# A change to a kernel

A Trainium2 kernel in raw Bass. Each change is traced through the code before it is run; then its result is given, and at the end why.

## The inputs

From the reference program:

~~~python
kernel_name = 'mk_conv_seq_d1_conv_nchw128_r4_c9ecd3'
~~~

The reference program's inputs, by name, type and shape:

~~~text
x: float32 [4, 32, 64, 64]
L0_conv_ln1_g: float32 [32]
L0_conv_ln1_b: float32 [32]
L0_conv_qkv_w: float32 [96, 32]
L0_conv_qkv_b: float32 [96]
L0_conv_rpb: float32 [225, 4]
L0_conv_proj_w: float32 [32, 32]
L0_conv_proj_b: float32 [32]
L0_conv_ln2_g: float32 [32]
L0_conv_ln2_b: float32 [32]
L0_conv_fc1_w: float32 [128, 32]
L0_conv_fc1_b: float32 [128]
L0_conv_fc2_w: float32 [32, 128]
L0_conv_fc2_b: float32 [32]
~~~

## The kernel

This version passes the check below.

~~~python
from contextlib import ExitStack
import concourse.bass as bass
from concourse import mybir
def swin_block_kernel(nc, x, ln1_g, ln1_b, qkv_w, qkv_b, rpb, proj_w, proj_b,
                      ln2_g, ln2_b, fc1_w, fc1_b, fc2_w, fc2_b, out):
    fp32 = mybir.dt.float32
    ALU, ACT, AX = mybir.AluOpType, mybir.ActivationFunctionType, mybir.AxisListType
    B, C, H, W = x.shape
    WS = 8
    NT = WS * WS
    NH = rpb.shape[1]
    HD = C // NH
    G = B
    NW = W // WS
    TC = WS * W
    NCH = H // WS
    HID = fc1_w.shape[0]
    SIDE = 2 * WS - 1
    NU = 8 * NCH
    NSB = 6
    x_v = x.rearrange("b c h w -> (b c) (h w)")
    out_v = out.rearrange("b c h w -> (b c) (h w)")
    ctx = ExitStack()
    with ctx:
        def sb(name, shape, dt=fp32):
            return ctx.enter_context(nc.sbuf_tensor(name, shape, dt))
        def sem(name):
            return ctx.enter_context(nc.semaphore(name))
        x_sb = sb("x_sb", [128, NCH, TC])
        x1_sb = sb("x1_sb", [128, NCH, TC])
        h2_sb = sb("h2_sb", [128, NCH, TC])
        y_sb = sb("y_sb", [128, NCH, TC])
        hid = sb("hid", [128, 2, G, TC])
        sq1 = sb("sq1", [128, TC])
        rstd1 = sb("rstd1", [128, TC])
        sq2 = sb("sq2", [128, TC])
        rstd2 = sb("rstd2", [128, TC])
        h1 = sb("h1", [128, 2, NW, NT])
        q_sb = sb("q_sb", [128, 2, TC])
        k_sb = sb("k_sb", [128, TC])
        k_m = sb("k_m", [128, 2, NH, TC])
        v_blk = sb("v_blk", [128, 2, NW * G, 64])
        s_sb = sb("s_sb", [128, NSB, 2, NH, NT])
        mx = sb("mx", [128, 4, 2 * NH])
        pt = sb("pt", [128, 8, 2, 2, 128])
        den = sb("den", [128, 2, 256])
        att = sb("att", [128, TC])
        ident = sb("ident", [128, 128])
        bmask = sb("bmask", [128, G, C])
        mean_m = sb("mean_m", [128, 128])
        cent_m = sb("cent_m", [128, 128])
        ones_h = sb("ones_h", [128, 2, 32])
        eps = sb("eps", [128, 1])
        sel = sb("sel", [128, G, NH])
        hmask = sb("hmask", [128, NH])
        raw_b = sb("raw_b", [NT, WS, WS * NH])
        bias_t = sb("bias_t", [128, NH, NT])
        vec_r = sb("vec_r", [9, C])
        vec_x = sb("vec_x", [9, G, C])
        vec = sb("vec", [128, 9])
        fc1_bc = sb("fc1_bc", [HID, 1])
        w_nat = sb("w_nat", [3 * C, C])
        w_rep = sb("w_rep", [3 * C, G, C])
        p_nat = sb("p_nat", [C, C])
        p_rep = sb("p_rep", [C, G, C])
        f1_nat = sb("f1_nat", [HID, C])
        f1_rep = sb("f1_rep", [HID, G, C])
        f2_nat = sb("f2_nat", [C, HID])
        raw_w = sb("raw_w", [128, 3, G, C])
        wqk = sb("wqk", [128, 2, 128])
        wv = sb("wv", [128, 2, G * 2, HD])
        wp = sb("wp", [128, G, C])
        f1_t = sb("f1_t", [128, HID])
        f1_s = sb("f1_s", [128, HID])
        f2_st = sb("f2_st", [HID, C])
        bq = sb("bq", [128, 4])
        fb1 = sb("fb1", [HID, 1])
        ps = ctx.enter_context(nc.psum_tensor("ps", [128, 8, TC], fp32))
        S_PS = [ps[:, 0, :], ps[:, 1, :]]
        T_PS = [ps[:, 2, :], ps[:, 3, :]]
        FA, FB = ps[:, 4, :], ps[:, 5, :]
        O_PS, D_PS = ps[:, 6, :], ps[:, 7, :]
        x_in = [sem(f"x_in{c}") for c in range(NCH)]
        w_in, late_in, bias_in = sem("w_in"), sem("late_in"), sem("bias_in")
        ident_ready, sel_ready, hmask_ready = sem("ident_ready"), sem("sel_ready"), sem("hmask_ready")
        const_ready, blank_v = sem("const_ready"), sem("blank_v")
        rep_ready, late_rep_ready = sem("rep_ready"), sem("late_rep_ready")
        setup_t, setup_v, setup_b = sem("setup_t"), sem("setup_v"), sem("setup_b")
        weights_ready, late_ready = sem("weights_ready"), sem("late_ready")
        centered1, squared1, var1_ready = sem("centered1"), sem("squared1"), sem("var1_ready")
        log1, rstd1_ready, h1_ready = sem("log1"), sem("rstd1_ready"), sem("h1_ready")
        q_ready, k_ready, q_copied, k_copied = sem("q_ready"), sem("k_ready"), sem("q_copied"), sem("k_copied")
        k_masked, v_ready, v_copied = sem("k_masked"), sem("v_ready"), sem("v_copied")
        scored, biased, maxed, shifted = sem("scored"), sem("biased"), sem("maxed"), sem("shifted")
        turned, expd = sem("turned"), sem("expd")
        attended, summed = sem("attended"), sem("summed")
        den_log, den_ready, divided = sem("den_log"), sem("den_ready"), sem("divided")
        projected, x1_ready = sem("projected"), sem("x1_ready")
        centered2, squared2, var2_ready = sem("centered2"), sem("squared2"), sem("var2_ready")
        log2, rstd2_ready, h2_ready = sem("log2"), sem("rstd2_ready"), sem("h2_ready")
        hidden_ready, gelu_ready, down_ready, y_ready = sem("hidden_ready"), sem("gelu_ready"), sem("down_ready"), sem("y_ready")
        stored = sem("stored")
        block = ctx.enter_context(nc.Block())
        def there(c):
            return 0 <= c < NCH
        def unit(c, r, u):
            return 8 * c + 2 * r + u
        @block.sync
        def _(sp):
            def load_x(c):
                sp.dma_start(x_sb[:, c, :], x_v[:, TC * c:TC * (c + 1)]).then_inc(x_in[c], 16)
            def load_vector(row, vector, landed):
                n = vector.shape[0] // C
                sp.dma_start(vec_r[row:row + n, :], vector.rearrange("(n c) -> n c", c=C)).then_inc(landed, 16)
            load_x(0)
            load_vector(2, qkv_b, w_in)
            load_x(1)
            sp.dma_start(p_nat[:, :], proj_w).then_inc(late_in, 16)
            sp.dma_start(f1_nat[:, :], fc1_w).then_inc(late_in, 16)
            sp.dma_start(f2_nat[:, :], fc2_w).then_inc(late_in, 16)
            for row, vector in ((5, proj_b), (6, ln2_g), (7, ln2_b), (8, fc2_b)):
                load_vector(row, vector, late_in)
            sp.dma_start(fc1_bc[:, :], fc1_b.rearrange("(p o) -> p o", o=1)).then_inc(late_in, 16)
            for c in range(2, NCH):
                load_x(c)
            for c in range(NCH):
                sp.wait_ge(y_ready, c + 1)
                sp.dma_start(out_v[:, TC * c:TC * (c + 1)], y_sb[:, c, :]).then_inc(stored, 16)
            sp.wait_ge(stored, 16 * NCH)
        @block.gpsimd
        def _(pool):
            pool.memset(ident[:, :], 0.0).then_inc(ident_ready, 1)
            pool.wait_ge(ident_ready, 1)
            pool.affine_select(out=ident[:, :], in_=ident[:, :], compare_op=ALU.not_equal, fill=1.0,
                               base=0, pattern=[[-1, 128]], channel_multiplier=1).then_inc(ident_ready, 1)
            pool.memset(sel[:, :, :], 1.0).then_inc(sel_ready, 1)
            pool.wait_ge(sel_ready, 1)
            pool.affine_select(out=sel[:, :, :], in_=sel[:, :, :], compare_op=ALU.is_ge, fill=0.0,
                               base=0, pattern=[[-C, G], [-HD, NH]], channel_multiplier=1).then_inc(sel_ready, 1)
            pool.wait_ge(sel_ready, 2)
            pool.affine_select(out=sel[:, :, :], in_=sel[:, :, :], compare_op=ALU.is_ge, fill=0.0,
                               base=HD - 1, pattern=[[C, G], [HD, NH]], channel_multiplier=-1).then_inc(sel_ready, 1)
            for ny in range(WS):
                pool.dma_start(raw_b[WS * ny:WS * (ny + 1), :, :],
                               bass.AP(rpb.tensor, rpb.offset + ny * SIDE * NH,
                                       [[NH, WS], [SIDE * NH, WS], [1, WS * NH]])).then_inc(bias_in, 16)
            pool.wait_ge(hmask_ready, 1)
            def mask_keys(f):
                pool.wait_ge(k_copied, f + 1)
                if f >= 2:
                    pool.wait_ge(scored, 8 * (f - 1))
                for h in range(NH):
                    ins = pool.tensor_scalar(k_m[:, f % 2, h, :], k_sb[:, :], hmask[:, h:h + 1], 1.0,
                                             ALU.mult, ALU.mult)
                ins.then_inc(k_masked, 1)
            def subtract_max(c, r, u):
                n = unit(c, r, u)
                pool.wait_ge(maxed, n + 1)
                tile = s_sb[:, n % NSB, :, :, :].rearrange("p a h m -> p (a h) m")
                pool.tensor_tensor(tile, tile, mx[:, n % 4, :].unsqueeze(2).to_broadcast([128, 2 * NH, NT]),
                                   ALU.subtract).then_inc(shifted, 1)
            for c in range(-1, NCH):
                f = c + 1
                for r in range(3):
                    if there(c):
                        subtract_max(c, r, 0)
                        subtract_max(c, r, 1)
                if there(f):
                    mask_keys(f)
                if there(c):
                    subtract_max(c, 3, 0)
                    subtract_max(c, 3, 1)
        @block.scalar
        def _(act):
            act.dma_start(w_nat[:, :], qkv_w).then_inc(w_in, 16)
            act.dma_start(vec_r[0:1, :], ln1_g.rearrange("(n c) -> n c", c=C)).then_inc(w_in, 16)
            act.dma_start(vec_r[1:2, :], ln1_b.rearrange("(n c) -> n c", c=C)).then_inc(w_in, 16)
            act.preload_act_table_set("natural_log_exp_and_others")
            act.wait_ge(const_ready, 1)
            def exp_unit(c, r, u):
                n = unit(c, r, u)
                act.wait_ge(turned, n + 1)
                if n >= 8:
                    act.wait_ge(attended, n // 4 - 1)
                    act.wait_ge(summed, n // 4 - 1)
                act.activation(pt[:, n % 8, :, :, :], T_PS[u].rearrange("p (a k n) -> p a k n", a=2, k=2),
                               ACT.Exp).then_inc(expd, 1)
            def square1(f):
                act.wait_ge(centered1, f + 1)
                if f >= 1:
                    act.wait_ge(var1_ready, f)
                act.activation(sq1[:, :], FA, ACT.Square).then_inc(squared1, 1)
            def inv_std1(f):
                act.wait_ge(var1_ready, f + 1)
                if f >= 1:
                    act.wait_ge(h1_ready, f)
                act.activation(rstd1[:, :], FB, ACT.Ln, bias=eps[:, :]).then_inc(log1, 1)
                act.wait_ge(log1, f + 1)
                act.activation(rstd1[:, :], rstd1[:, :], ACT.Exp, scale=-0.5).then_inc(rstd1_ready, 1)
            def copy_qk(f):
                if f == 0:
                    act.wait_ge(weights_ready, 1)
                act.wait_ge(k_ready, f + 1)
                if f >= 1:
                    act.wait_ge(k_masked, f)
                act.activation(k_sb[:, :], FB, ACT.Identity, bias=bq[:, 1:2]).then_inc(k_copied, 1)
                act.wait_ge(q_ready, f + 1)
                if f >= 2:
                    act.wait_ge(scored, 8 * (f - 1))
                act.activation(q_sb[:, f % 2, :], FA, ACT.Identity, bias=bq[:, 0:1], scale=HD ** -0.5)\
                   .then_inc(q_copied, 1)
            def copy_v(f):
                act.wait_ge(v_ready, f + 1)
                if f == 0:
                    act.wait_ge(blank_v, 1)
                if f >= 2:
                    act.wait_ge(attended, 2 * (f - 1))
                for hh in range(2):
                    r = slice(NT * hh, NT * (hh + 1))
                    dst = v_blk[r, f % 2, :, 16:48].rearrange("p w (k e) -> p w k e", e=16)
                    dst = dst[:, :, ::-1, HD * hh:HD * (hh + 1)]
                    src = FA[r].rearrange("p (w k d) -> p w k d", k=2, d=HD)
                    ins = act.activation(dst, src, ACT.Copy)
                ins.then_inc(v_copied, 1)
            def inv_den(c, t):
                n = 2 * c + t
                act.wait_ge(summed, n + 1)
                if n >= 2:
                    act.wait_ge(divided, n - 1)
                act.activation(den[:, t, :], D_PS[:, 256 * t:256 * (t + 1)], ACT.Ln).then_inc(den_log, 1)
                act.wait_ge(den_log, n + 1)
                act.activation(den[:, t, :], den[:, t, :], ACT.Exp, scale=-1.0).then_inc(den_ready, 1)
            def square2(p):
                act.wait_ge(centered2, p + 1)
                if p >= 1:
                    act.wait_ge(var2_ready, p)
                act.activation(sq2[:, :], D_PS, ACT.Square).then_inc(squared2, 1)
            def inv_std2(p):
                act.wait_ge(var2_ready, p + 1)
                if p >= 1:
                    act.wait_ge(h2_ready, p)
                act.activation(rstd2[:, :], O_PS, ACT.Ln, bias=eps[:, :]).then_inc(log2, 1)
                act.wait_ge(log2, p + 1)
                act.activation(rstd2[:, :], rstd2[:, :], ACT.Exp, scale=-0.5).then_inc(rstd2_ready, 1)
            for c in range(-1, NCH + 1):
                f, p = c + 1, c - 1
                if there(p):
                    exp_unit(p, 3, 0)
                    exp_unit(p, 3, 1)
                if there(f):
                    square1(f)
                if there(p):
                    inv_den(p, 1)
                if there(c):
                    exp_unit(c, 0, 0)
                    exp_unit(c, 0, 1)
                if there(f):
                    inv_std1(f)
                if there(c):
                    exp_unit(c, 1, 0)
                    exp_unit(c, 1, 1)
                if there(p):
                    square2(p)
                if there(f):
                    copy_qk(f)
                if there(p):
                    inv_std2(p)
                if there(c):
                    exp_unit(c, 2, 0)
                    exp_unit(c, 2, 1)
                if there(f):
                    copy_v(f)
                if there(c):
                    inv_den(c, 0)
            act.preload_act_table_set("gelu_and_others")
            act.wait_ge(late_ready, 1)
            for c in range(NCH):
                for g in range(G):
                    act.wait_ge(hidden_ready, 4 * c + g + 1)
                    if c >= 2:
                        act.wait_ge(down_ready, c - 1)
                    act.activation(hid[:, c % 2, g, :], ps[:, 4 * (c % 2) + g, :], ACT.Gelu, bias=fb1[:, :])\
                       .then_inc(gelu_ready, 1)
        @block.vector
        def _(dve):
            dve.memset(eps[:, :], 1e-5)
            dve.memset(ones_h[:, :, :], 0.0)
            dve.memset(bmask[:, :, :], 0.0).then_inc(setup_v, 1)
            dve.wait_ge(setup_v, 1)
            for g in range(G):
                dve.memset(bmask[C * g:C * (g + 1), g, :], 1.0)
            for hh in range(2):
                for hp in range(2):
                    h = 2 * hp + hh
                    ins = dve.memset(ones_h[NT * hh:NT * (hh + 1), hp, HD * h:HD * (h + 1)], 1.0)
            ins.then_inc(setup_v, 1)
            dve.wait_ge(setup_v, 2)
            bm = bmask[:, :, :].rearrange("p g c -> p (g c)")
            dve.tensor_scalar(mean_m[:, :], bm, 1.0 / C, None, ALU.mult).then_inc(setup_v, 1)
            dve.wait_ge(setup_v, 3)
            dve.wait_ge(ident_ready, 2)
            dve.tensor_tensor(cent_m[:, :], ident[:, :], mean_m[:, :], ALU.subtract).then_inc(const_ready, 1)
            dve.memset(v_blk[:, :, :, :], 0.0).then_inc(blank_v, 1)
            dve.wait_ge(sel_ready, 3)
            dve.reduce_sum(hmask[:, :], sel[:, :, :].rearrange("p g h -> p h g"), AX.X).then_inc(hmask_ready, 1)
            def bcast(ap, n):
                return ap.unsqueeze(1).to_broadcast([n, G, C])
            dve.wait_ge(w_in, 16 * 4)
            dve.tensor_copy(w_rep[:, :, :], bcast(w_nat[:, :], 3 * C))
            dve.tensor_copy(vec_x[0:5, :, :], bcast(vec_r[0:5, :], 5)).then_inc(rep_ready, 1)
            def set_up_weights():
                dve.wait_ge(setup_t, 1)
                dve.tensor_copy(vec[:, 0:5], T_PS[0][:, 0:5])
                for s in range(3):
                    ins = dve.tensor_tensor(raw_w[:, s, :, :], bcast(T_PS[0][:, 128 + C * s:128 + C * (s + 1)], 128),
                                            bmask[:, :, :], ALU.mult)
                ins.then_inc(setup_b, 1)
                dve.wait_ge(setup_b, 1)
                raw = raw_w[:, :, :, :].rearrange("p s g c -> p s (g c)")
                dve.tensor_scalar(wqk[:, :, :], raw[:, 0:2, :], vec[:, 0:1], None, ALU.mult)
                dve.tensor_scalar(wv[:, :, :, :].rearrange("p v k d -> p k v d"),
                                  raw[:, 2, :].rearrange("p (k v d) -> p k v d", v=2, d=HD), vec[:, 0:1], None,
                                  ALU.mult).then_inc(setup_b, 1)
                dve.wait_ge(setup_t, 2)
                dve.tensor_scalar(bq[:, 0:1], T_PS[1][:, 0:1], vec[:, 2:3], HD ** -0.5, ALU.add, ALU.mult)
                dve.tensor_scalar(bq[:, 1:2], T_PS[1][:, 1:2], vec[:, 3:4], None, ALU.add)
                dve.tensor_scalar(bq[:, 2:3], T_PS[1][:, 2:3], vec[:, 4:5], None, ALU.add).then_inc(weights_ready, 1)
            def set_up_late():
                dve.wait_ge(bias_in, 16 * WS)
                table = raw_b[:, :, :].rearrange("p y (x h) -> p h (y x)", h=NH)
                for ab in range(2):
                    dve.tensor_copy(bias_t[NT * ab:NT * (ab + 1), :, :], table[:, :, ::-1])
                dve.wait_ge(late_in, 16 * 8)
                dve.tensor_copy(p_rep[:, :, :], bcast(p_nat[:, :], C))
                dve.tensor_copy(f1_rep[:, :, :], bcast(f1_nat[:, :], HID))
                dve.tensor_copy(vec_x[:, :, :], bcast(vec_r[:, :], 9)).then_inc(late_rep_ready, 1)
                dve.wait_ge(setup_t, 3)
                dve.tensor_copy(vec[:, 5:9], O_PS[:, 5:9])
                dve.tensor_tensor(wp[:, :, :], bcast(O_PS[:, 32:64], 128), bmask[:, :, :], ALU.mult)
                dve.tensor_copy(f1_t[:, :], O_PS[:, 128:256])
                dve.tensor_copy(f2_st[:, :], O_PS[:, 64:96]).then_inc(setup_b, 1)
                dve.wait_ge(setup_b, 3)
                dve.tensor_scalar(f1_s[:, :], f1_t[:, :], vec[:, 6:7], None, ALU.mult)
                dve.wait_ge(setup_t, 4)
                dve.tensor_scalar(fb1[:, :], D_PS[:, 1:2], fc1_bc[:, :], None, ALU.add)
                dve.tensor_scalar(bq[:, 3:4], D_PS[:, 0:1], vec[:, 5:6], None, ALU.add).then_inc(late_ready, 1)
                dve.wait_ge(late_ready, 1)
            def add_bias(c, r, u):
                n = unit(c, r, u)
                dve.wait_ge(scored, n + 1)
                if n >= NSB:
                    dve.wait_ge(turned, n - NSB + 1)
                dve.tensor_tensor(s_sb[:, n % NSB, :, :, :].rearrange("p a h m -> p a (h m)"),
                                  S_PS[u].rearrange("p (a k) -> p a k", a=2),
                                  bias_t[:, :, :].rearrange("p h m -> p (h m)").unsqueeze(1)
                                  .to_broadcast([128, 2, NH * NT]), ALU.add).then_inc(biased, 1)
            def find_max(c, r, u):
                n = unit(c, r, u)
                dve.wait_ge(biased, n + 1)
                if n >= 4:
                    dve.wait_ge(shifted, n - 3)
                dve.reduce_max(mx[:, n % 4, :], s_sb[:, n % NSB, :, :, :].rearrange("p a h m -> p (a h) m"), AX.X)\
                   .then_inc(maxed, 1)
            def norm1(f):
                dve.wait_ge(rstd1_ready, f + 1)
                if f >= 2:
                    dve.wait_ge(v_ready, f - 1)
                dve.tensor_tensor(h1[:, f % 2, :, :].rearrange("p w (i j) -> p w i j", i=WS),
                                  FA.rearrange("p (i w j) -> p w i j", i=WS, j=WS),
                                  rstd1[:, :].rearrange("p (i w j) -> p w i j", i=WS, j=WS),
                                  ALU.mult).then_inc(h1_ready, 1)
            def divide(c, t):
                n = 2 * c + t
                dve.wait_ge(attended, n + 1)
                dve.wait_ge(den_ready, n + 1)
                if t == 0 and c >= 1:
                    dve.wait_ge(projected, c)
                dst = att[:, :].rearrange("p (i w j) -> p w i j", i=WS, j=WS)[:, 4 * t:4 * (t + 1)]
                dve.tensor_tensor(dst, O_PS[:, 256 * t:256 * (t + 1)].rearrange("p (w i j) -> p w i j", w=4, i=WS),
                                  den[:, t, :].rearrange("p (w i j) -> p w i j", w=4, i=WS),
                                  ALU.mult).then_inc(divided, 1)
            def residual(p):
                dve.wait_ge(projected, p + 1)
                dve.scalar_tensor_tensor(out=x1_sb[:, p, :], in0=O_PS, scalar=bq[:, 3:4], in1=x_sb[:, p, :],
                                         op0=ALU.add, op1=ALU.add).then_inc(x1_ready, 1)
            def norm2(p):
                dve.wait_ge(rstd2_ready, p + 1)
                dve.tensor_tensor(h2_sb[:, p, :], D_PS, rstd2[:, :], ALU.mult).then_inc(h2_ready, 1)
            set_up_weights()
            for c in range(-1, NCH + 1):
                f, p = c + 1, c - 1
                if there(p):
                    divide(p, 0)
                if there(c):
                    add_bias(c, 0, 0)
                    find_max(c, 0, 0)
                    add_bias(c, 0, 1)
                    find_max(c, 0, 1)
                    add_bias(c, 1, 0)
                    find_max(c, 1, 0)
                if there(p):
                    divide(p, 1)
                if there(c):
                    add_bias(c, 1, 1)
                    find_max(c, 1, 1)
                if there(p):
                    residual(p)
                if there(c):
                    add_bias(c, 2, 0)
                if there(f):
                    norm1(f)
                if there(c):
                    find_max(c, 2, 0)
                    add_bias(c, 2, 1)
                    find_max(c, 2, 1)
                    add_bias(c, 3, 0)
                    find_max(c, 3, 0)
                if there(p):
                    norm2(p)
                if there(c):
                    add_bias(c, 3, 1)
                    find_max(c, 3, 1)
                if c == -1:
                    set_up_late()
            for c in range(NCH):
                dve.wait_ge(down_ready, c + 1)
                dve.scalar_tensor_tensor(out=y_sb[:, c, :], in0=ps[:, 4 * (c % 2), :], scalar=vec[:, 8:9],
                                         in1=x1_sb[:, c, :], op0=ALU.add, op1=ALU.add).then_inc(y_ready, 1)
        @block.tensor
        def _(pe):
            def set_up_weights():
                pe.wait_ge(rep_ready, 1)
                pe.transpose(T_PS[0][:, 0:5], vec_x[0:5, :, :].rearrange("p g c -> p (g c)"), ident[0:5, 0:5])
                pe.transpose(T_PS[0][:, 128:128 + 3 * C], w_rep[:, :, :].rearrange("p g c -> p (g c)"),
                             ident[0:3 * C, 0:3 * C]).then_inc(setup_t, 1)
            def set_up_biases():
                pe.wait_ge(setup_b, 1)
                for s in range(3):
                    ins = pe.matmul(T_PS[1][:, s:s + 1], raw_w[:, s, :, :].rearrange("p g c -> p (g c)"), vec[:, 1:2],
                                    start=True, stop=True)
                ins.then_inc(setup_t, 1)
            def set_up_late():
                pe.wait_ge(late_rep_ready, 1)
                pe.transpose(O_PS[:, 0:9], vec_x[:, :, :].rearrange("p g c -> p (g c)"), ident[0:9, 0:9])
                pe.transpose(O_PS[:, 32:64], p_rep[:, :, :].rearrange("p g c -> p (g c)"), ident[0:C, 0:C])
                pe.transpose(O_PS[:, 64:96], f2_nat[:, :], ident[0:C, 0:C])
                pe.transpose(O_PS[:, 128:256], f1_rep[:, :, :].rearrange("p g c -> p (g c)"), ident[:, :])\
                  .then_inc(setup_t, 1)
                pe.wait_ge(setup_b, 3)
                pe.wait_ge(weights_ready, 1)
                pe.matmul(D_PS[:, 0:1], wp[:, :, :].rearrange("p g c -> p (g c)"), bq[:, 2:3], start=True, stop=True)
                pe.matmul(D_PS[:, 1:2], f1_t[0:C, :], vec[0:C, 7:8], start=True, stop=True).then_inc(setup_t, 1)
            def center1(f):
                pe.wait_ge(x_in[f], 16)
                if f >= 1:
                    pe.wait_ge(v_copied, f)
                pe.matmul(FA, cent_m[:, :], x_sb[:, f, :], start=True, stop=True).then_inc(centered1, 1)
            def variance1(f):
                pe.wait_ge(squared1, f + 1)
                if f >= 1:
                    pe.wait_ge(k_copied, f)
                pe.matmul(FB, mean_m[:, :], sq1[:, :], start=True, stop=True).then_inc(var1_ready, 1)
            def make_qk(f):
                pe.wait_ge(h1_ready, f + 1)
                if f == 0:
                    pe.wait_ge(setup_b, 2)
                h = h1[:, f % 2, :, :].rearrange("p w n -> p (w n)")
                pe.matmul(FB, wqk[:, 1, :], h, start=True, stop=True).then_inc(k_ready, 1)
                pe.matmul(FA, wqk[:, 0, :], h, start=True, stop=True).then_inc(q_ready, 1)
            def make_v(f):
                pe.wait_ge(q_copied, f + 1)
                for w in range(NW):
                    for hh in range(2):
                        ins = pe.matmul(FA[NT * hh:NT * (hh + 1), NT * w:NT * (w + 1)], h1[:, f % 2, w, :],
                                        wv[:, hh, :, :].rearrange("p k d -> p (k d)"), start=True, stop=True,
                                        tile_position=(0, NT * hh))
                ins.then_inc(v_ready, 1)
            def score(c, r):
                if r == 0:
                    pe.wait_ge(q_copied, c + 1)
                    pe.wait_ge(k_masked, c + 1)
                n = unit(c, r, 0)
                if n >= 2:
                    pe.wait_ge(biased, n)
                for pr in range(2):
                    for ab in range(2):
                        w = 4 * (r // 2) + 2 * pr + ab
                        for u in range(2):
                            g = 2 * (r % 2) + u
                            ins = pe.matmul(S_PS[u][NT * ab:NT * (ab + 1), 256 * pr:256 * (pr + 1)],
                                            q_sb[C * g:C * (g + 1), c % 2, NT * w:NT * (w + 1)],
                                            k_m[C * g:C * (g + 1), c % 2, :, NT * w:NT * (w + 1)],
                                            start=True, stop=True, tile_position=(C * g, NT * ab))
                            if pr == 1 and ab == 1:
                                ins.then_inc(scored, 1)
            def turn(c, r):
                for u in range(2):
                    n = unit(c, r, u)
                    pe.wait_ge(shifted, n + 1)
                    if n >= 2:
                        pe.wait_ge(expd, n - 1)
                    for pr in range(2):
                        for hp in range(2):
                            i = 2 * pr + hp
                            ins = pe.transpose(T_PS[u][:, 128 * i:128 * (i + 1)],
                                               s_sb[:, n % NSB, pr, 2 * hp:2 * hp + 2, :].rearrange("p h m -> p (h m)"),
                                               ident[:, :])
                    ins.then_inc(turned, 1)
            def attend(c, t):
                pe.wait_ge(expd, 8 * c + 4 * t + 4)
                pe.wait_ge(v_copied, c + 1)
                if t == 1:
                    pe.wait_ge(divided, 2 * c + 1)
                elif c >= 1:
                    pe.wait_ge(log2, c)
                else:
                    pe.wait_ge(setup_b, 3)
                for pr in range(2):
                    for ab in range(2):
                        w = 4 * t + 2 * pr + ab
                        for hp in range(2):
                            for g in range(G):
                                ins = pe.matmul(O_PS[C * g:C * (g + 1), NT * w:NT * (w + 1)],
                                                v_blk[:, c % 2, G * w + g, 32 * (1 - hp):32 * (2 - hp)],
                                                pt[:, (4 * t + g) % 8, pr, hp, NT * ab:NT * (ab + 1)],
                                                start=(hp == 0), stop=(hp == 1), tile_position=(0, C * g))
                ins.then_inc(attended, 1)
            def sum_keys(c, t):
                if t == 1:
                    pe.wait_ge(den_log, 2 * c + 1)
                elif c >= 1:
                    pe.wait_ge(h2_ready, c)
                else:
                    pe.wait_ge(late_ready, 1)
                for hp in range(2):
                    for g in range(G):
                        ins = pe.matmul(D_PS[C * g:C * (g + 1), 256 * t:256 * (t + 1)], ones_h[:, hp, :],
                                        pt[:, (4 * t + g) % 8, :, hp, :], start=(hp == 0), stop=(hp == 1),
                                        tile_position=(0, C * g))
                ins.then_inc(summed, 1)
            def project(p):
                pe.wait_ge(divided, 2 * p + 2)
                pe.matmul(O_PS, wp[:, :, :].rearrange("p g c -> p (g c)"), att[:, :], start=True, stop=True)\
                  .then_inc(projected, 1)
            def center2(p):
                pe.wait_ge(x1_ready, p + 1)
                pe.wait_ge(den_log, 2 * p + 2)
                pe.matmul(D_PS, cent_m[:, :], x1_sb[:, p, :], start=True, stop=True).then_inc(centered2, 1)
            def variance2(p):
                pe.wait_ge(squared2, p + 1)
                pe.matmul(O_PS, mean_m[:, :], sq2[:, :], start=True, stop=True).then_inc(var2_ready, 1)
            pe.wait_ge(const_ready, 1)
            set_up_weights()
            center1(0)
            set_up_biases()
            variance1(0)
            make_qk(0)
            make_v(0)
            set_up_late()
            for c in range(NCH + 1):
                f, p = c + 1, c - 1
                if there(c):
                    score(c, 0)
                if there(p):
                    turn(p, 3)
                if there(f):
                    center1(f)
                if there(p):
                    attend(p, 1)
                    sum_keys(p, 1)
                if there(c):
                    score(c, 1)
                    turn(c, 0)
                if there(f):
                    variance1(f)
                if there(p):
                    project(p)
                if there(c):
                    score(c, 2)
                    turn(c, 1)
                if there(p):
                    center2(p)
                if there(f):
                    make_qk(f)
                if there(p):
                    variance2(p)
                if there(c):
                    score(c, 3)
                    turn(c, 2)
                if there(f):
                    make_v(f)
                if there(c):
                    attend(c, 0)
                    sum_keys(c, 0)
            def up(c):
                if c == 0:
                    pe.wait_ge(late_ready, 1)
                    pe.wait_ge(biased, NU)
                    pe.wait_ge(expd, NU)
                if c == 1:
                    pe.wait_ge(v_copied, NCH)
                    pe.wait_ge(k_copied, NCH)
                    pe.wait_ge(log2, NCH)
                    pe.wait_ge(h2_ready, NCH)
                for g in range(G):
                    if c >= 2:
                        pe.wait_ge(gelu_ready, 4 * (c - 2) + g + 1)
                        if g == 0:
                            pe.wait_ge(y_ready, c - 1)
                    pe.matmul(ps[:, 4 * (c % 2) + g, :], f1_s[C * g:C * (g + 1), :], h2_sb[C * g:C * (g + 1), c, :],
                              start=True, stop=True, tile_position=(C * g, 0)).then_inc(hidden_ready, 1)
            def down(c):
                pe.wait_ge(gelu_ready, 4 * c + 4)
                for g in range(G):
                    ins = pe.matmul(ps[C * g:C * (g + 1), 4 * (c % 2), :], f2_st[:, :], hid[:, c % 2, g, :],
                                    start=True, stop=True, tile_position=(0, C * g))
                ins.then_inc(down_ready, 1)
            up(0)
            up(1)
            for c in range(NCH):
                down(c)
                if c + 2 < NCH:
                    up(c + 2)
_INS = ['x', 'L0_conv_ln1_g', 'L0_conv_ln1_b', 'L0_conv_qkv_w', 'L0_conv_qkv_b', 'L0_conv_rpb', 'L0_conv_proj_w',
        'L0_conv_proj_b', 'L0_conv_ln2_g', 'L0_conv_ln2_b', 'L0_conv_fc1_w', 'L0_conv_fc1_b', 'L0_conv_fc2_w',
        'L0_conv_fc2_b']
def kernel(**inputs):
    import numpy as _np
    import concourse.bacc as _bacc
    from concourse import mybir as _mybir
    from concourse.bass_utils import run_bass_kernel_spmd as _run
    nc = _bacc.Bacc("TRN2", target_bir_lowering=False, num_devices=1)
    arrays, args = {}, []
    for name in _INS:
        a = _np.ascontiguousarray(inputs[name])
        arrays[f"in_{name}_dram"] = a
        args.append(nc.dram_tensor(f"in_{name}_dram", a.shape, _mybir.dt.from_np(a.dtype), kind="ExternalInput").ap())
    shape = _np.shape(inputs['x'])
    args.append(nc.dram_tensor("out_0_dram", shape, _mybir.dt.float32, kind="ExternalOutput").ap())
    swin_block_kernel(nc, *args)
    r = _run(nc, [arrays], core_ids=[0])
    return r.results[0]["out_0_dram"]
~~~

## The check

Each version is built for the chip and then run in the instruction-level simulator with its race detector on. The run must end, and the outputs must be finite and agree with the reference within bounds. A version can fail by a data race, a semaphore race, a deadlock, NaN or inf, wrong values, a read of memory that it has not written, or a refusal by the build. The simulator fills memory that was never written with NaN and refuses most reads of bytes that still belong to an earlier tile.

## Change 1, to the kernel above

~~~diff
--- before.py
+++ after.py
@@ -98,6 +98,7 @@
         projected, x1_ready = sem("projected"), sem("x1_ready")
         centered2, squared2, var2_ready = sem("centered2"), sem("squared2"), sem("var2_ready")
         log2, rstd2_ready, h2_ready = sem("log2"), sem("rstd2_ready"), sem("h2_ready")
+        kept2 = sem("kept2")
         hidden_ready, gelu_ready, down_ready, y_ready = sem("hidden_ready"), sem("gelu_ready"), sem("down_ready"), sem("y_ready")
         stored = sem("stored")
         block = ctx.enter_context(nc.Block())
@@ -159,12 +160,18 @@
                 tile = s_sb[:, n % NSB, :, :, :].rearrange("p a h m -> p (a h) m")
                 pool.tensor_tensor(tile, tile, mx[:, n % 4, :].unsqueeze(2).to_broadcast([128, 2 * NH, NT]),
                                    ALU.subtract).then_inc(shifted, 1)
-            for c in range(-1, NCH):
+            def norm2(p):
+                pool.wait_ge(kept2, p + 1)
+                pool.wait_ge(rstd2_ready, p + 1)
+                pool.tensor_tensor(h2_sb[:, p, :], h2_sb[:, p, :], rstd2[:, :], ALU.mult).then_inc(h2_ready, 1)
+            for c in range(-1, NCH + 2):
                 f = c + 1
                 for r in range(3):
                     if there(c):
                         subtract_max(c, r, 0)
                         subtract_max(c, r, 1)
+                    if r == 0 and there(c - 2):
+                        norm2(c - 2)
                 if there(f):
                     mask_keys(f)
                 if there(c):
@@ -197,17 +204,18 @@
                 act.activation(rstd1[:, :], FB, ACT.Ln, bias=eps[:, :]).then_inc(log1, 1)
                 act.wait_ge(log1, f + 1)
                 act.activation(rstd1[:, :], rstd1[:, :], ACT.Exp, scale=-0.5).then_inc(rstd1_ready, 1)
-            def copy_qk(f):
+            def copy_k(f):
                 if f == 0:
                     act.wait_ge(weights_ready, 1)
                 act.wait_ge(k_ready, f + 1)
                 if f >= 1:
                     act.wait_ge(k_masked, f)
                 act.activation(k_sb[:, :], FB, ACT.Identity, bias=bq[:, 1:2]).then_inc(k_copied, 1)
+            def copy_q(f):
                 act.wait_ge(q_ready, f + 1)
                 if f >= 2:
                     act.wait_ge(scored, 8 * (f - 1))
-                act.activation(q_sb[:, f % 2, :], FA, ACT.Identity, bias=bq[:, 0:1], scale=HD ** -0.5)\
+                act.activation(q_sb[:, f % 2, :], FB, ACT.Identity, bias=bq[:, 0:1], scale=HD ** -0.5)\
                    .then_inc(q_copied, 1)
             def copy_v(f):
                 act.wait_ge(v_ready, f + 1)
@@ -231,47 +239,47 @@
                 act.wait_ge(den_log, n + 1)
                 act.activation(den[:, t, :], den[:, t, :], ACT.Exp, scale=-1.0).then_inc(den_ready, 1)
             def square2(p):
-                act.wait_ge(centered2, p + 1)
+                act.wait_ge(kept2, p + 1)
                 if p >= 1:
                     act.wait_ge(var2_ready, p)
-                act.activation(sq2[:, :], D_PS, ACT.Square).then_inc(squared2, 1)
+                act.activation(sq2[:, :], h2_sb[:, p, :], ACT.Square).then_inc(squared2, 1)
             def inv_std2(p):
                 act.wait_ge(var2_ready, p + 1)
                 if p >= 1:
                     act.wait_ge(h2_ready, p)
-                act.activation(rstd2[:, :], O_PS, ACT.Ln, bias=eps[:, :]).then_inc(log2, 1)
+                act.activation(rstd2[:, :], FB, ACT.Ln, bias=eps[:, :]).then_inc(log2, 1)
                 act.wait_ge(log2, p + 1)
                 act.activation(rstd2[:, :], rstd2[:, :], ACT.Exp, scale=-0.5).then_inc(rstd2_ready, 1)
-            for c in range(-1, NCH + 1):
+            for c in range(-1, NCH + 2):
                 f, p = c + 1, c - 1
                 if there(p):
                     exp_unit(p, 3, 0)
                     exp_unit(p, 3, 1)
+                    inv_den(p, 0)
                 if there(f):
                     square1(f)
-                if there(p):
-                    inv_den(p, 1)
+                if there(p - 1):
+                    inv_std2(p - 1)
                 if there(c):
                     exp_unit(c, 0, 0)
                     exp_unit(c, 0, 1)
                 if there(f):
                     inv_std1(f)
+                if there(p):
+                    inv_den(p, 1)
                 if there(c):
                     exp_unit(c, 1, 0)
                     exp_unit(c, 1, 1)
-                if there(p):
-                    square2(p)
-                if there(f):
-                    copy_qk(f)
-                if there(p):
-                    inv_std2(p)
+                if there(f):
+                    copy_k(f)
+                    copy_v(f)
                 if there(c):
                     exp_unit(c, 2, 0)
                     exp_unit(c, 2, 1)
                 if there(f):
-                    copy_v(f)
-                if there(c):
-                    inv_den(c, 0)
+                    copy_q(f)
+                if there(p):
+                    square2(p)
             act.preload_act_table_set("gelu_and_others")
             act.wait_ge(late_ready, 1)
             for c in range(NCH):
@@ -364,7 +372,7 @@
             def norm1(f):
                 dve.wait_ge(rstd1_ready, f + 1)
                 if f >= 2:
-                    dve.wait_ge(v_ready, f - 1)
+                    dve.wait_ge(q_ready, f - 1)
                 dve.tensor_tensor(h1[:, f % 2, :, :].rearrange("p w (i j) -> p w i j", i=WS),
                                   FA.rearrange("p (i w j) -> p w i j", i=WS, j=WS),
                                   rstd1[:, :].rearrange("p (i w j) -> p w i j", i=WS, j=WS),
@@ -383,42 +391,43 @@
                 dve.wait_ge(projected, p + 1)
                 dve.scalar_tensor_tensor(out=x1_sb[:, p, :], in0=O_PS, scalar=bq[:, 3:4], in1=x_sb[:, p, :],
                                          op0=ALU.add, op1=ALU.add).then_inc(x1_ready, 1)
-            def norm2(p):
-                dve.wait_ge(rstd2_ready, p + 1)
-                dve.tensor_tensor(h2_sb[:, p, :], D_PS, rstd2[:, :], ALU.mult).then_inc(h2_ready, 1)
+            def keep2(p):
+                dve.wait_ge(centered2, p + 1)
+                dve.tensor_copy(h2_sb[:, p, :], D_PS).then_inc(kept2, 1)
             set_up_weights()
             for c in range(-1, NCH + 1):
                 f, p = c + 1, c - 1
-                if there(p):
-                    divide(p, 0)
                 if there(c):
                     add_bias(c, 0, 0)
                     find_max(c, 0, 0)
                     add_bias(c, 0, 1)
                     find_max(c, 0, 1)
+                if there(p):
+                    divide(p, 0)
+                if there(c):
                     add_bias(c, 1, 0)
                     find_max(c, 1, 0)
-                if there(p):
-                    divide(p, 1)
-                if there(c):
                     add_bias(c, 1, 1)
                     find_max(c, 1, 1)
-                if there(p):
-                    residual(p)
+                if there(f):
+                    norm1(f)
                 if there(c):
                     add_bias(c, 2, 0)
-                if there(f):
-                    norm1(f)
+                if there(p):
+                    divide(p, 1)
                 if there(c):
                     find_max(c, 2, 0)
                     add_bias(c, 2, 1)
                     find_max(c, 2, 1)
+                if there(p):
+                    residual(p)
+                if there(c):
                     add_bias(c, 3, 0)
                     find_max(c, 3, 0)
-                if there(p):
-                    norm2(p)
-                if there(c):
                     add_bias(c, 3, 1)
+                if there(p):
+                    keep2(p)
+                if there(c):
                     find_max(c, 3, 1)
                 if c == -1:
                     set_up_late()
@@ -450,25 +459,41 @@
                 pe.wait_ge(weights_ready, 1)
                 pe.matmul(D_PS[:, 0:1], wp[:, :, :].rearrange("p g c -> p (g c)"), bq[:, 2:3], start=True, stop=True)
                 pe.matmul(D_PS[:, 1:2], f1_t[0:C, :], vec[0:C, 7:8], start=True, stop=True).then_inc(setup_t, 1)
-            def center1(f):
+            def straight(out, w, rhs):
+                for r in (0, 64):
+                    ins = pe.matmul(out[r:r + 64, :], w[r:r + 64, r:r + 64], rhs[r:r + 64, :], start=True, stop=True,
+                                    tile_position=(r, r))
+                return ins
+            def crossed(out, w, rhs):
+                for r in (0, 64):
+                    ins = pe.matmul(out[64 - r:128 - r, :], w[r:r + 64, r:r + 64], rhs[r:r + 64, :], start=True,
+                                    stop=True, tile_position=(r, 64 - r))
+                return ins
+            def wait_center1(f):
                 pe.wait_ge(x_in[f], 16)
                 if f >= 1:
                     pe.wait_ge(v_copied, f)
-                pe.matmul(FA, cent_m[:, :], x_sb[:, f, :], start=True, stop=True).then_inc(centered1, 1)
+            def center1(f):
+                crossed(FA, cent_m, x_sb[:, f, :]).then_inc(centered1, 1)
             def variance1(f):
                 pe.wait_ge(squared1, f + 1)
+                if f >= 3:
+                    pe.wait_ge(log2, f - 2)
                 if f >= 1:
-                    pe.wait_ge(k_copied, f)
+                    pe.wait_ge(q_copied, f)
                 pe.matmul(FB, mean_m[:, :], sq1[:, :], start=True, stop=True).then_inc(var1_ready, 1)
-            def make_qk(f):
+            def wait_k(f):
                 pe.wait_ge(h1_ready, f + 1)
+                pe.wait_ge(log1, f + 1)
                 if f == 0:
                     pe.wait_ge(setup_b, 2)
-                h = h1[:, f % 2, :, :].rearrange("p w n -> p (w n)")
-                pe.matmul(FB, wqk[:, 1, :], h, start=True, stop=True).then_inc(k_ready, 1)
-                pe.matmul(FA, wqk[:, 0, :], h, start=True, stop=True).then_inc(q_ready, 1)
+            def make_k(f):
+                straight(FB, wqk[:, 1, :], h1[:, f % 2, :, :].rearrange("p w n -> p (w n)")).then_inc(k_ready, 1)
+            def wait_q(f):
+                pe.wait_ge(k_copied, f + 1)
+            def make_q(f):
+                straight(FB, wqk[:, 0, :], h1[:, f % 2, :, :].rearrange("p w n -> p (w n)")).then_inc(q_ready, 1)
             def make_v(f):
-                pe.wait_ge(q_copied, f + 1)
                 for w in range(NW):
                     for hh in range(2):
                         ins = pe.matmul(FA[NT * hh:NT * (hh + 1), NT * w:NT * (w + 1)], h1[:, f % 2, w, :],
@@ -512,7 +537,7 @@
                 if t == 1:
                     pe.wait_ge(divided, 2 * c + 1)
                 elif c >= 1:
-                    pe.wait_ge(log2, c)
+                    pe.wait_ge(x1_ready, c)
                 else:
                     pe.wait_ge(setup_b, 3)
                 for pr in range(2):
@@ -529,7 +554,7 @@
                 if t == 1:
                     pe.wait_ge(den_log, 2 * c + 1)
                 elif c >= 1:
-                    pe.wait_ge(h2_ready, c)
+                    pe.wait_ge(kept2, c)
                 else:
                     pe.wait_ge(late_ready, 1)
                 for hp in range(2):
@@ -538,60 +563,81 @@
                                         pt[:, (4 * t + g) % 8, :, hp, :], start=(hp == 0), stop=(hp == 1),
                                         tile_position=(0, C * g))
                 ins.then_inc(summed, 1)
+            def wait_project(p):
+                pe.wait_ge(divided, 2 * p + 2)
             def project(p):
-                pe.wait_ge(divided, 2 * p + 2)
-                pe.matmul(O_PS, wp[:, :, :].rearrange("p g c -> p (g c)"), att[:, :], start=True, stop=True)\
-                  .then_inc(projected, 1)
-            def center2(p):
+                crossed(O_PS, wp[:, :, :].rearrange("p g c -> p (g c)"), att).then_inc(projected, 1)
+            def wait_center2(p):
                 pe.wait_ge(x1_ready, p + 1)
                 pe.wait_ge(den_log, 2 * p + 2)
-                pe.matmul(D_PS, cent_m[:, :], x1_sb[:, p, :], start=True, stop=True).then_inc(centered2, 1)
+            def center2(p):
+                crossed(D_PS, cent_m, x1_sb[:, p, :]).then_inc(centered2, 1)
+            def wait_variance2(p):
+                pe.wait_ge(squared2, p + 1)
+                pe.wait_ge(q_copied, min(p + 3, NCH))
             def variance2(p):
-                pe.wait_ge(squared2, p + 1)
-                pe.matmul(O_PS, mean_m[:, :], sq2[:, :], start=True, stop=True).then_inc(var2_ready, 1)
+                straight(FB, mean_m, sq2).then_inc(var2_ready, 1)
             pe.wait_ge(const_ready, 1)
             set_up_weights()
+            wait_center1(0)
             center1(0)
             set_up_biases()
             variance1(0)
-            make_qk(0)
+            wait_k(0)
+            make_k(0)
             make_v(0)
+            wait_q(0)
+            make_q(0)
             set_up_late()
-            for c in range(NCH + 1):
+            for c in range(NCH + 2):
                 f, p = c + 1, c - 1
                 if there(c):
                     score(c, 0)
                 if there(p):
                     turn(p, 3)
+                    sum_keys(p, 0)
+                if there(f):
+                    wait_center1(f)
+                if there(p - 1):
+                    wait_variance2(p - 1)
+                    variance2(p - 1)
                 if there(f):
                     center1(f)
                 if there(p):
                     attend(p, 1)
-                    sum_keys(p, 1)
                 if there(c):
                     score(c, 1)
                     turn(c, 0)
                 if there(f):
                     variance1(f)
                 if there(p):
-                    project(p)
+                    sum_keys(p, 1)
                 if there(c):
                     score(c, 2)
                     turn(c, 1)
-                if there(p):
-                    center2(p)
-                if there(f):
-                    make_qk(f)
-                if there(p):
-                    variance2(p)
+                if there(f):
+                    wait_k(f)
+                if there(p):
+                    wait_project(p)
+                if there(f):
+                    make_k(f)
+                if there(p):
+                    project(p)
+                if there(f):
+                    make_v(f)
                 if there(c):
                     score(c, 3)
                     turn(c, 2)
                 if there(f):
-                    make_v(f)
+                    wait_q(f)
+                if there(p):
+                    wait_center2(p)
+                if there(f):
+                    make_q(f)
+                if there(p):
+                    center2(p)
                 if there(c):
                     attend(c, 0)
-                    sum_keys(c, 0)
             def up(c):
                 if c == 0:
                     pe.wait_ge(late_ready, 1)
@@ -599,9 +645,11 @@
                     pe.wait_ge(expd, NU)
                 if c == 1:
                     pe.wait_ge(v_copied, NCH)
-                    pe.wait_ge(k_copied, NCH)
+                    pe.wait_ge(q_copied, NCH)
                     pe.wait_ge(log2, NCH)
-                    pe.wait_ge(h2_ready, NCH)
+                    pe.wait_ge(x1_ready, NCH)
+                    pe.wait_ge(kept2, NCH)
+                pe.wait_ge(h2_ready, c + 1)
                 for g in range(G):
                     if c >= 2:
                         pe.wait_ge(gelu_ready, 4 * (c - 2) + g + 1)
@@ -612,8 +660,8 @@
             def down(c):
                 pe.wait_ge(gelu_ready, 4 * c + 4)
                 for g in range(G):
-                    ins = pe.matmul(ps[C * g:C * (g + 1), 4 * (c % 2), :], f2_st[:, :], hid[:, c % 2, g, :],
-                                    start=True, stop=True, tile_position=(0, C * g))
+                    ins = pe.matmul(ps[C * (g ^ 2):C * ((g ^ 2) + 1), 4 * (c % 2), :], f2_st[:, :], hid[:, c % 2, g, :],
+                                    start=True, stop=True, tile_position=(0, C * (g ^ 2)))
                 ins.then_inc(down_ready, 1)
             up(0)
             up(1)
~~~

### Trace

1. The hunks, in order.
- Adds semaphore `kept2`.
- Pool: new `norm2(p)`, in place on `h2_sb[:, p, :]`; the loop runs to `NCH + 1`.
- ACT: `copy_qk` splits; q now comes from `FB`. `square2` reads `h2_sb`, `inv_std2` reads `FB`; the loop is reordered and one trip longer.
- DVE: `norm1` waits on `q_ready`; `norm2` becomes `keep2` (copy `D_PS` to `h2_sb`); order changed.
- PE helpers: `straight`, `crossed`; waits separated from matmuls; q and variance2 move to `FB`.
- PE `attend` waits on `x1_ready`, `sum_keys` on `kept2`; loop reordered, one trip longer, `sum_keys(c, 0)` moved to the next trip.
- `up` waits changed; `down` writes row group `g ^ 2`.

2. Values: does `crossed` misplace images? Here C=32, G=4, TC=512. `center1` sends rows 0-63 (images 0,1) to `FA` rows 64-127, and the reverse. `mean_m`, `wqk` and `wv` repeat the same block per image, so h1, q, k, v and `att` all hold image `g ^ 2` in group g. `project` is crossed with diagonal blocks of `wp`, which brings the rows back before `residual` adds `x_sb`. `center2` crosses again, so `h2_sb` is swapped; `up` keeps that and `down` writes `ps[C * (g ^ 2)...`, restoring the order for `x1_sb`. The dropped off-diagonal 64-blocks are zero: `bmask` is block diagonal in 32s. Biases are equal per group. Values are intact.

3. Legality. Each helper matmul is K=64, M=64, N=512 with positions (0,64),(64,0) or (0,0),(64,64), agreeing with the operands' start partitions. Two row tiles share a bank, which the Trainium skill's PSUM page warns about, quoting a general AWS restriction; its measured collision is for one bank and quadrant, while these outputs lie in quadrants {0,1} and {2,3}, and different quadrants ran clean between engines. A residual risk, not a shown fault. Each `start=True` covers only its own quadrants. Pool's `norm2` touches SBUF only.

4. FB's chain in a middle trip, c=3 (f=4, p=2). `make_q(3)` was in FB; `wait_variance2(1)` waits `q_copied >= min(4, NCH)`, which is `copy_q(3)`. `variance2(1)` writes FB; `inv_std2(1)` reads it and raises `log2` to 2. `variance1(4)` waits `log2 >= 2`, as `f - 2` = 2. Then `log1 >= 5` precedes `make_k(4)`, and `k_copied >= 5` precedes `make_q(4)`. Early: f=1,2 skip the log2 wait, but the first `variance2(0)` is at c=2, where f=3 waits `log2 >= 1`. Late: at c=NCH and NCH+1 no variance1 comes between two variance2 calls. `variance2(NCH-1)` waits `squared2 >= NCH`; ACT reaches that square only after `act.wait_ge(log2, p + 1)` for NCH-2. The reader is therefore finished.

5. FA: q left this bank. `make_v(f)` follows `wait_k`, whose `h1_ready >= f+1` comes after `norm1` read FA; that followed `squared1`. `center1(f+1)` waits `v_copied`. `h1` slot reuse waits `q_ready >= f-1`, the q of f-2. On PE q comes after k and v, and the skill's TensorE page says matmuls complete in program order. All three readers are covered.

6. O and D. Previously `attend(c,0)` waited on `log2` because variance2 used O; now O's last reader is `residual(c-1)`, and `x1_ready >= c` covers it. D: `sum_keys(p,0)` waits `kept2 >= p`, meaning `keep2(p-1)` has emptied D; `sum_keys(p,1)` waits `den_log >= 2p+1`; `center2(p)` waits `den_log >= 2p+2`. For p=0, `late_ready` covers setup's use of D.

7. Does delayed `sum_keys(p,0)` read pt too early or too late? It has no expd wait, but `attend(p,0)` earlier on PE waited `expd >= 8p+4`. Overwriting unit 8c waits `summed >= 2c-1`, exactly `sum_keys(c-1,0)`. Units 8c+4 on wait `summed >= 2c`, which is `sum_keys(p,1)`, issued before `turn(c,2)`. Both ends hold.

8. h2_sb: `keep2` writes; `square2` waits `kept2`; `norm2` waits `kept2` and `rstd2_ready`, reached through square2, variance2 and inv_std2, so the in-place write follows the square's read. rstd2 reuse waits `h2_ready >= p`; sq2 reuse waits `var2_ready >= p`.

9. Deadlock, trip c=3, p=2, f=4, units 24-31. PE: `score(3,0)` needs `biased >= 24` and `k_masked >= 4`, from trip 2. `turn(2,3)` needs `shifted` 23, 24, whose `find_max(2,3,1)` follows `keep2(1)`; its `center2(1)` was issued on PE in trip 2. `sum_keys(2,0)` frees ACT's `inv_den(2,0)`, placed directly after the exps of that turn. `variance2(1)` needs `square2(1)`, ACT's last item of trip 2. `attend(2,1)` needs `divided >= 5`: DVE does `divide(2,0)` after two add/max pairs, needing only `score(3,0)` and shifted up to 22.

10. Continuing: `turn(3,0)` needs Pool's sub(3,0), placed before `norm2(1)`; Pool then waits for `inv_std2(1)`, whose input PE already issued. `variance1(4)` and `sum_keys(2,1)` free `inv_std1(4)` and `inv_den(2,1)`, both before exp(3,1). `wait_k(4)` needs `norm1(4)`, after find_max(3,1,1). `wait_project(2)` needs `divide(2,1)`, after `add_bias(3,2,0)`, whose `score(3,2)` is already issued. `score(3,3)` needs `biased >= 30`, before `residual(2)`. ACT's copy_k, copy_v come before exp(3,2), and make_k, make_v before turn(3,2). `wait_center2(2)` needs residual, whose `projected` is issued. `keep2(2)` follows add_bias(3,3,1), whose `score(3,3)` precedes `center2(2)`. Pool's `mask_keys(4)` needs copy_k(4). No backward edge appears.

11. First trip: prelude runs k, v, `wait_q(0)`, q; ACT's c=-1 order is copy_k, copy_v, copy_q, in agreement. DVE does norm1(0) before `set_up_late`, which PE calls after make_q(0).

12. Last trips: ACT, Pool and PE run to NCH+1, so `variance2(NCH-1)`, `inv_std2(NCH-1)` and `norm2(NCH-1)` exist; DVE to NCH gives `keep2(NCH-1)`. `up(c)` waits `h2_ready >= c+1`; `up(1)` waits for FA (`v_copied`), FB (`q_copied`, `log2`), O (`x1_ready`) and D (`kept2`).

13. Nothing found fails. The riskiest new access is FB shared by var1, k, q and var2, closed by `pe.wait_ge(log2, f - 2)` and `q_copied`, with the paired row tiles in one bank as the remaining doubt. The version is expected to pass.

Verdict before the run: it passes the check (chance of passing: 88 in 100).

### Result

The version passed the check. It also gave the right result on a Trainium2 chip.

## Why change 1 passed

A near version failed with a data race:

~~~text
PsumBankConflict: PSUM bank conflict (core 0): Activation READ(ps) and the earlier DVE READ(ps) both use PSUM bank 7, partitions 0-31, and nothing orders them: the earlier instruction is DVE instruction #76 and engine Activation is only synchronized with DVE instructions through #72.
Prior Instruction I-1075 : DVE TensorCopy wait:S[centered2]>=1 out=[dt.float32@h2_sb_set:[[4096, 128], [1, 512]]] in=[dt.float32@ps_set+3584:[[4096, 128], [1, 512]]]  update:S[kept2]++1
[cut]
~~~

From that version to this one:

~~~diff
--- before.py
+++ after.py
@@ -240,8 +240,8 @@
                 act.activation(den[:, t, :], den[:, t, :], ACT.Exp, scale=-1.0).then_inc(den_ready, 1)
             def square2(p):
-                act.wait_ge(centered2, p + 1)
+                act.wait_ge(kept2, p + 1)
                 if p >= 1:
                     act.wait_ge(var2_ready, p)
-                act.activation(sq2[:, :], D_PS, ACT.Square).then_inc(squared2, 1)
+                act.activation(sq2[:, :], h2_sb[:, p, :], ACT.Square).then_inc(squared2, 1)
             def inv_std2(p):
                 act.wait_ge(var2_ready, p + 1)
@@ -555,5 +555,4 @@
                     pe.wait_ge(den_log, 2 * c + 1)
                 elif c >= 1:
-                    pe.wait_ge(squared2, c)
                     pe.wait_ge(kept2, c)
                 else:
@@ -650,5 +649,4 @@
                     pe.wait_ge(log2, NCH)
                     pe.wait_ge(x1_ready, NCH)
-                    pe.wait_ge(squared2, NCH)
                     pe.wait_ge(kept2, NCH)
                 pe.wait_ge(h2_ready, c + 1)
~~~

The riskiest place is bank 7, `D_PS`. After `center2(p)`, the new `keep2` copies it out on the Vector engine: `dve.tensor_copy(h2_sb[:, p, :], D_PS).then_inc(kept2, 1)`. The near version let ScalarE square the same bank after `act.wait_ge(centered2, p + 1)`, with no wait on `kept2`. Both readers were then released by one PE increment and nothing ordered them; the message names the pair, an Activation READ against DVE instruction #76, the `TensorCopy` that updates `kept2`.

The rule comes from the message and from the Trainium skill's PSUM page: two engines on one bank and quadrant collide, reads against reads included.

In this version `act.wait_ge(kept2, p + 1)` puts the square after the copy, and its operand is `h2_sb[:, p, :]` in SBUF, so `keep2` is the only reader of `D_PS` after `center2`. That is why `pe.wait_ge(kept2, c)` in `sum_keys` and `pe.wait_ge(kept2, NCH)` in `up` free bank 7 without the `squared2` waits. The in-place Pool `norm2` cannot overtake the square: it waits on `rstd2_ready`, which follows `squared2` through `variance2` and `inv_std2`.

The trace in hindsight. Steps 6 and 8 decided it: `kept2` empties D, and "`square2` waits `kept2`". Neither says that two reads of one bank would conflict. Step 10's orders hold: "`wait_k(4)` needs `norm1(4)`, after find_max(3,1,1)" is right, and "ACT's copy_k, copy_v come before exp(3,2), and make_k, make_v before turn(3,2)" also holds: PE issues `turn(c, 2)` after `make_v(f)`. Step 9's "needing only `score(3,0)` and shifted up to 22" is too narrow: `add_bias(3,0,1)` also waits `turned >= 20`, and `divide(2,0)` itself waits `attended >= 5` and `den_ready >= 5`. PE has issued `turn(2,1)`, `attend(2,0)` and `sum_keys(2,0)` by then, so the conclusion stands. Step 3's doubt over paired row tiles in one bank is settled by the simulator pass for the checker and by the right result on the chip for this run; outputs lie in different quadrants.

To carry over. When a change adds a second engine's read of a PSUM bank, check that the two reads are ordered with each other, not merely both after the write; reading the SBUF copy behind the copier's semaphore removes the pair.
